# Loading of the per-group query/key stacks in attention: row pieces per DMA and the semaphore counts that follow

A Trainium2 kernel in raw Bass, reviewed for correctness before it was run.

## The reference

~~~python
import numpy as np
import jax
import jax.numpy as jnp
def _softmax(x, axis=-1):
    return jax.nn.softmax(x, axis=axis)
def _gelu(x):
    return jax.nn.gelu(x, approximate=True)
def _silu(x):
    return jax.nn.silu(x)
def _sigmoid(x):
    return jax.nn.sigmoid(x)
def _layernorm(x, axis=-1, eps=1e-05):
    m = jnp.mean(x, axis=axis, keepdims=True)
    v = jnp.var(x, axis=axis, keepdims=True)
    return (x - m) / jnp.sqrt(v + eps)
def _scatter_add(tgt, idx, src, axis=0):
    return tgt.at[idx].add(src)
def _segment_sum(src, seg, n):
    return jax.ops.segment_sum(src, seg, n)
kernel_name = 'mk_cond_seq_d1_seqx_r4_e9ce3f'
def setup_inputs(seed: int=0):
    np.random.seed(seed)
    _w = jnp.asarray
    def _rec_inputs():
        import jax
        import jax.numpy as jnp
        _rk = jax.random.key(seed)
        x = 1.648e-05 + 1 * jax.random.normal(jax.random.fold_in(_rk, 1), (2, 1024, 288), jnp.float32)
        _lenS = 1024 - jax.random.randint(jax.random.fold_in(_rk, 7), (2,), 0, max(1, 1024 // 4) + 1, jnp.int32)
        _lenS2 = 1024 - jax.random.randint(jax.random.fold_in(_rk, 8), (2,), 0, max(1, 1024 // 4) + 1, jnp.int32)
        cond_1152 = 0.00914911 + 1.00357 * jax.random.normal(jax.random.fold_in(_rk, 11), (2, 288), jnp.float32)
        return (x, cond_1152)
    x, cond_1152 = _rec_inputs()
    def _L0_cond_setup():
        import jax, jax.numpy as jnp
        import numpy as np
        NUM_HEADS = 16
        NUM_EXPERTS = 4
        TOP_K = 2
        LN_EPS = 1e-06
        def _ln(h):
            mu = jnp.mean(h, axis=-1, keepdims=True)
            var = jnp.var(h, axis=-1, keepdims=True)
            return (h - mu) * jax.lax.rsqrt(var + LN_EPS)
        def _modulate(h, shift, scale):
            return h * (1.0 + scale[:, None, :]) + shift[:, None, :]
        key = jax.random.key(seed)
        ks = jax.random.split(key, 12)
        B, N, C = (8, 256, 288)
        H = 4 * C
        E = NUM_EXPERTS
        s = 0.02
        return {'x': jax.random.normal(ks[0], (B, N, C), jnp.float32), 'c': jax.random.normal(ks[1], (B, C), jnp.float32), 'w_adaln': jax.random.normal(ks[2], (C, 6 * C), jnp.float32) * s, 'b_adaln': jnp.zeros((6 * C,), jnp.float32), 'w_qkv': jax.random.normal(ks[3], (C, 3 * C), jnp.float32) * s, 'b_qkv': jnp.zeros((3 * C,), jnp.float32), 'w_proj': jax.random.normal(ks[4], (C, C), jnp.float32) * s, 'b_proj': jnp.zeros((C,), jnp.float32), 'w_gate': jax.random.normal(ks[5], (C, E), jnp.float32) * s, 'w1': jax.random.normal(ks[6], (E, C, H), jnp.float32) * s, 'b1': jnp.zeros((E, H), jnp.float32), 'w2': jax.random.normal(ks[7], (E, H, C), jnp.float32) * s, 'b2': jnp.zeros((E, C), jnp.float32)}
    _L0_cond_all = _L0_cond_setup()
    _L0_cond_in = {k: v for k, v in _L0_cond_all.items() if k in ('w_adaln', 'b_adaln', 'w_qkv', 'b_qkv', 'w_proj', 'b_proj', 'w_gate', 'w1', 'b1', 'w2', 'b2')}
    del _L0_cond_all
    return {'x': x, 'cond_1152': cond_1152, 'L0_cond_w_adaln': _L0_cond_in['w_adaln'], 'L0_cond_b_adaln': _L0_cond_in['b_adaln'], 'L0_cond_w_qkv': _L0_cond_in['w_qkv'], 'L0_cond_b_qkv': _L0_cond_in['b_qkv'], 'L0_cond_w_proj': _L0_cond_in['w_proj'], 'L0_cond_b_proj': _L0_cond_in['b_proj'], 'L0_cond_w_gate': _L0_cond_in['w_gate'], 'L0_cond_w1': _L0_cond_in['w1'], 'L0_cond_b1': _L0_cond_in['b1'], 'L0_cond_w2': _L0_cond_in['w2'], 'L0_cond_b2': _L0_cond_in['b2']}
def reference(x, cond_1152, L0_cond_w_adaln, L0_cond_b_adaln, L0_cond_w_qkv, L0_cond_b_qkv, L0_cond_w_proj, L0_cond_b_proj, L0_cond_w_gate, L0_cond_w1, L0_cond_b1, L0_cond_w2, L0_cond_b2):
    import jax
    import jax.numpy as jnp
    def _L0_cond_ref(x, c, w_adaln, b_adaln, w_qkv, b_qkv, w_proj, b_proj, w_gate, w1, b1, w2, b2):
        import jax, jax.numpy as jnp
        import numpy as np
        NUM_HEADS = 16
        NUM_EXPERTS = 4
        TOP_K = 2
        LN_EPS = 1e-06
        def _ln(h):
            mu = jnp.mean(h, axis=-1, keepdims=True)
            var = jnp.var(h, axis=-1, keepdims=True)
            return (h - mu) * jax.lax.rsqrt(var + LN_EPS)
        def _modulate(h, shift, scale):
            return h * (1.0 + scale[:, None, :]) + shift[:, None, :]
        B, N, C = x.shape
        nh = NUM_HEADS
        hd = C // nh
        mod = jax.nn.silu(c) @ w_adaln + b_adaln
        sh_msa, sc_msa, g_msa, sh_mlp, sc_mlp, g_mlp = jnp.split(mod, 6, axis=-1)
        h = _modulate(_ln(x), sh_msa, sc_msa)
        qkv = (h @ w_qkv + b_qkv).reshape(B, N, 3, nh, hd).transpose(2, 0, 3, 1, 4)
        q, k, v = (qkv[0], qkv[1], qkv[2])
        attn = jax.nn.softmax(jnp.einsum('bhqd,bhkd->bhqk', q, k) * hd ** (-0.5), axis=-1)
        o = jnp.einsum('bhqk,bhkd->bhqd', attn, v).transpose(0, 2, 1, 3).reshape(B, N, C)
        o = o @ w_proj + b_proj
        x = x + g_msa[:, None, :] * o
        xn = _modulate(_ln(x), sh_mlp, sc_mlp)
        xf = xn.reshape(-1, C)
        gate_logits = xf @ w_gate
        topk_logits, topk_idx = jax.lax.top_k(gate_logits, TOP_K)
        gates = jax.nn.softmax(topk_logits, axis=-1)
        cw = jnp.sum(jax.nn.one_hot(topk_idx, NUM_EXPERTS, dtype=xf.dtype) * gates[..., None], axis=1)
        hmid = jax.nn.gelu(jnp.einsum('tc,ech->eth', xf, w1) + b1[:, None, :], approximate=True)
        eo = jnp.einsum('eth,ehc->etc', hmid, w2) + b2[:, None, :]
        moe = jnp.einsum('te,etc->tc', cw, eo).reshape(B, N, C)
        return x + g_mlp[:, None, :] * moe
    x = _L0_cond_ref(x, cond_1152, L0_cond_w_adaln, L0_cond_b_adaln, L0_cond_w_qkv, L0_cond_b_qkv, L0_cond_w_proj, L0_cond_b_proj, L0_cond_w_gate, L0_cond_w1, L0_cond_b1, L0_cond_w2, L0_cond_b2)
    return x
_drawn_inputs = setup_inputs
def setup_inputs(seed=0):
    import zlib
    import numpy as np
    out = dict(_drawn_inputs(seed))
    spreads = {'L0_cond_b_adaln': (0.0, 0.428),
     'L0_cond_b_qkv': (0.0, 0.8),
     'L0_cond_b_proj': (0.0, 0.339),
     'L0_cond_b1': (0.0, 0.8),
     'L0_cond_b2': (0.0, 0.525)}
    factors = {'L0_cond_w_qkv': 8.0,
     'L0_cond_w_proj': 5.351,
     'L0_cond_w_gate': 2.874,
     'L0_cond_w1': 2.695}
    for name, (base, spread) in spreads.items():
        noise = np.random.default_rng([zlib.crc32(name.encode()), seed]).standard_normal(out[name].shape)
        drawn = base * np.exp(spread * noise) if base else spread * noise
        out[name] = jnp.asarray(drawn.astype(out[name].dtype))
    for name, factor in factors.items():
        out[name] = (out[name] * factor).astype(out[name].dtype)
    return out
~~~

## The kernel before

This version passed the check below.

Parts that the change does not touch are left out, as marked.

~~~python
from contextlib import ExitStack
import concourse.bass as bass
from concourse import mybir
ALU = mybir.AluOpType
ACT = mybir.ActivationFunctionType
AX = mybir.AxisListType
F32 = mybir.dt.float32
F32R = mybir.dt.float32r
P = 128
B, N, C = 2, 1024, 288
T = B * N
NT = T // P
NH, HD = 16, 18
HP = 32
HA = HD + 1
GH = 4
NG = NH // GH
GG = B * NG
GC = GH * HD
HALF = N // 2
KT = N // P
QT = HALF // P
MOD = 6 * C
NE, H = 4, 1152
HT = H // P
CH = 512
NCH = T // CH
TCH = CH // P
EXPERT_WORDS = (3 + 2) * H + 2 * HT * C
REM = C - 2 * P
LN_EPS = 1e-6
SCALE = HD ** -0.5
SH_MSA, SC_MSA = 0, C
G_MSA, SH_MLP, SC_MLP, G_MLP = 0, C, 2 * C, 3 * C
PRODUCTS = [(0, 0, 0, 0), (0, 1, 0, 1), (0, 2, 0, 2), (0, 0, 1, 0), (0, 1, 1, 1), (1, 0, 0, 0), (1, 1, 0, 1)]
def f32(ap):
    return ap.bitcast(F32)
def split_weights(eng, hi, lo, raw, done):
    n = done[1]
    eng.tensor_copy(hi, raw).then_inc(done[0], 1)
    eng.wait_ge(done[0], n + 1)
    eng.tensor_tensor(lo, raw[:, 0:2], f32(hi[:, 0:2]), ALU.subtract).then_inc(done[0], 1)
    for i, q in enumerate((1, 3)):
        s = slice(q * HP, q * HP + REM)
        eng.wait_ge(done[0], n + 2 + i)
        eng.tensor_tensor(hi[s, 2], raw[s, 2], f32(hi[s, 2]), ALU.subtract).then_inc(done[0], 1)
    eng.wait_ge(done[0], n + 4)
def load_rows(eng, dst, w, sem):
    eng.dma_start(dst[:, 0:2], w[0:2 * P].rearrange("(k p) n -> p k n", p=P)).then_inc(sem, 16)
    for q in range(4):
        eng.dma_start(dst[q * HP:q * HP + REM, 2], w[2 * P:C]).then_inc(sem, 16)
LOADS = 5
def rounds(*stages, extra=None):
# ... lines 54 to 59 left out
def build_kernel(nc, x, cond, w_adaln, b_adaln, w_qkv, b_qkv, w_proj, b_proj, w_gate, w1, b1, w2, b2, out):
    outer = ExitStack()
    def sb(stack, name, shape, dt=F32):
        return stack.enter_context(nc.sbuf_tensor(name, shape, dt))
    def pb(stack, name, shape, dt=F32):
        return stack.enter_context(nc.psum_tensor(name, shape, dt))
    def sem(stack, name):
        return stack.enter_context(nc.semaphore(name))
    o_dram = nc.dram_tensor("o_scratch", (B, 2, P, QT, C), F32, kind="Internal").ap()
# ... lines 69 to 71 left out
    with outer:
# ... lines 73 to 81 left out
        with setup_and_attention:
            v_aug = sb(setup_and_attention, "v_aug", [P, NT, NH, HA])
            wqk = (sb(setup_and_attention, "wqk_raw", [P, 3, 2, GC]),
                   sb(setup_and_attention, "wqk_hi", [P, 3, 2, GH, HP], F32R),
                   sb(setup_and_attention, "wqk_lo", [P, 2, 2, GH, HP], F32R),
                   sb(setup_and_attention, "bqk", [P, GG, 2]),
                   sem(setup_and_attention, "w_ld"), sem(setup_and_attention, "w_split"),
                   sem(setup_and_attention, "bias_ld"))
            heads = HeadParts(nc, sb, sem, setup_and_attention, x_hi, x_lo, wqk)
            late.stage_in(heads.parts)
            setup(nc, sb, pb, sem, xt, cond, w_adaln, b_adaln, w_qkv, b_qkv, x_hi, x_lo, mod_late, ident, half_neg, v_aug,
                  wqk, heads, outputs_in.tiles)
            attention(nc, sb, pb, sem, w_qkv, ident, v_aug, wqk, heads, o_dram, late, outputs_in)
        experts(nc, sb, pb, sem, xt, ot, b2, mod_late, ident, half_neg, late, outputs_in)
class OutputTiles:
    BUFS = 4
# ... lines 98 to 108 left out
def split_tiles(flat, hi_tiles, lo_tiles, n, at):
    mid, end = at + hi_tiles * n, at + (hi_tiles + lo_tiles) * n
    return (flat[:, at:mid].rearrange("p (k n) -> p k n", k=hi_tiles),
            flat[:, mid:end].rearrange("p (k n) -> p k n", k=lo_tiles))
class LateWeights:
    PIECE = 3 * P
    PIECES = 6
    def __init__(self, nc, sb, sem, outer, w_proj, b_proj, w_gate, w1, b1, w2, stretch):
# ... lines 117 to 121 left out
        self.wg_lo = sb(outer, "wg_lo", [P, 2, NE], F32R)
        self.bp_raw = sb(outer, "bp_raw", [2 * HP, C])
        self.bp = sb(outer, "bp", [2 * HP, C], F32R)
        self.ones = sb(outer, "ones", [2 * HP, P], F32R)
        self.b1c = sb(outer, "b1c", [P, NE, HT])
        self.b1_ld = sem(outer, "b1_ld")
# ... lines 128 to 140 left out
    def add_place(self, flat):
        self.places.append((split_tiles(flat, 3, 2, H, 0), split_tiles(flat, HT, HT, C, 5 * H)))
    def stage_in(self, parts):
        words = f32(parts[:].rearrange("p a b n -> p (a b n)"))
        n = 3 * self.PIECE
        self.raw0 = [words[:, i * n:(i + 1) * n].rearrange("p (k n) -> p k n", k=3) for i in range(2)]
        self.wp_raw = words[:, 2 * n:2 * n + 3 * C].rearrange("p (k n) -> p k n", k=3)
        self.wg_raw = words[:, 2 * n + 3 * C:2 * n + 3 * (C + NE)].rearrange("p (k n) -> p k n", k=3)
    def raw(self, e, i):
        return self.raw0[i % 2] if e == 0 else self.w_raw[:, i % 2]
    def load_biases(self, eng):
        eng.dma_start(self.b1c[:], self.b1.rearrange("e (t p) -> p e t", p=P)).then_inc(self.b1_ld, 16)
    def load_projections(self, eng):
        eng.wait_ge(self.bp_zero, 1)
        for q in range(2):
            eng.dma_start(self.bp_raw[q * HP:q * HP + 1], self.b_proj.rearrange("(a n) -> a n", a=1))\
               .then_inc(self.bp_ld, 16)
        load_rows(eng, self.wp_raw, self.w_proj, self.wp_ld)
# ... lines 159 to 161 left out
    def split_projections(self, eng):
# ... lines 163 to 166 left out
        eng.wait_ge(self.bp_ok, 2)
        eng.tensor_tensor(self.bp[HP:HP + 1], self.bp_raw[HP:HP + 1], f32(self.bp[HP:HP + 1]), ALU.subtract)\
           .then_inc(self.bp_ok, 1)
        eng.wait_ge(self.bp_ok, 3)
# ... lines 171 to 176 left out
    def load_piece(self, eng, e, i):
# ... lines 178 to 181 left out
        if i < 3:
# ... lines 183 to 185 left out
            for q in range(4):
                eng.dma_start(buf[q * HP:q * HP + REM, 2], self.w1[e, 2 * P:C, c]).then_inc(self.piece_ld[i % 2], 16)
        else:
            r = slice((i - 3) * self.PIECE, (i - 2) * self.PIECE)
            eng.dma_start(buf[:, :, 0:C], self.w2[e, r].rearrange("(k p) n -> p k n", p=P))\
               .then_inc(self.piece_ld[i % 2], 16)
    def split_piece(self, pool, e, i):
        nc, (w1s, w2s), raw = self.nc, self.places[e % 2], self.raw(e, i)
        if i < 3:
            c = slice(i * self.PIECE, (i + 1) * self.PIECE)
            hi, lo = (w[:, :, c] for w in w1s)
        else:
            r = slice(3 * (i - 3), 3 * (i - 2))
            raw, hi, lo = raw[:, :, 0:C], w2s[0][:, r], w2s[1][:, r]
        loads = (LOADS, 2 * LOADS, 2 * LOADS + 1) if i % 2 == 0 else (LOADS, LOADS + 1, LOADS + 2)
        pool.wait_ge(self.piece_ld[i % 2], 16 * (loads[2] * e + loads[i // 2]))
        nc.gpsimd.tensor_copy(hi, raw).then_inc(self.piece_hi, 1)
        pool.wait_ge(self.piece_hi, self.PIECES * e + i + 1)
        if i >= 3:
            nc.gpsimd.tensor_tensor(lo, raw, f32(hi), ALU.subtract).then_inc(self.piece_ok, 1)
            return
        steps = 6 * e + 2 * i
        nc.gpsimd.tensor_tensor(lo, raw[:, 0:2], f32(hi[:, 0:2]), ALU.subtract).then_inc(self.piece_step, 1)
        pool.wait_ge(self.piece_step, steps + 1)
        nc.gpsimd.tensor_tensor(hi[HP:2 * HP, 2], raw[HP:2 * HP, 2], f32(hi[HP:2 * HP, 2]), ALU.subtract)\
          .then_inc(self.piece_step, 1)
        pool.wait_ge(self.piece_step, steps + 2)
        nc.gpsimd.tensor_tensor(hi[3 * HP:P, 2], raw[3 * HP:P, 2], f32(hi[3 * HP:P, 2]), ALU.subtract)\
          .then_inc(self.piece_ok, 1)
        pool.wait_ge(self.piece_ok, self.PIECES * e + i + 1)
def load_group_weights(sp, w_qkv, wqk_raw, w_ld, g):
    c = (g % NG) * GC
    for k in range(2):
        sp.dma_start(wqk_raw[:, k], w_qkv[k * P:(k + 1) * P, 0:2 * C]
                     .rearrange("p (a n) -> p a n", a=2)[:, :, c:c + GC]).then_inc(w_ld, 16)
    for q in range(4):
        sp.dma_start(wqk_raw[q * HP:q * HP + REM, 2], w_qkv[2 * P:C, 0:2 * C]
                     .rearrange("p (a n) -> p a n", a=2)[:, :, c:c + GC]).then_inc(w_ld, 16)
def split_group_weights(eng, wqk, g):
    wqk_raw, wqk_hi, wqk_lo, _, w_ld, w_split, _ = wqk
    eng.wait_ge(w_ld, 16 * 6 * (g + 1))
    hi = wqk_hi[:, :, :, :, 0:HD].rearrange("p k a h d -> p (k a) h d")
    lo = wqk_lo[:, :, :, :, 0:HD].rearrange("p k a h d -> p (k a) h d")
    raw = wqk_raw[:].rearrange("p k a (h d) -> p (k a) h d", d=HD)
    eng.tensor_copy(hi, raw).then_inc(w_split, 1)
    eng.wait_ge(w_split, 4 * g + 1)
    eng.tensor_tensor(lo, raw[:, 0:4], f32(hi[:, 0:4]), ALU.subtract).then_inc(w_split, 1)
    for i, q in enumerate((1, 3)):
        r = slice(q * HP, q * HP + REM)
        eng.wait_ge(w_split, 4 * g + 2 + i)
        eng.tensor_tensor(hi[r, 4:6], raw[r, 4:6], f32(hi[r, 4:6]), ALU.subtract).then_inc(w_split, 1)
    eng.wait_ge(w_split, 4 * g + 4)
class HeadParts:
    Q_LO, Q_HI, K_HI, K_LO = range(4)
    def __init__(self, nc, sb, sem, stack, x_hi, x_lo, wqk):
        self.nc, self.x, self.wqk = nc, (x_hi, x_lo), wqk
        self.parts = sb(stack, "parts", [P, 4, 2, HALF], F32R)
        self.proj_f = sb(stack, "proj_f", [P, 2, HALF])
        self.stacks = [sb(stack, "stack0", [3 * HP, GH, 2, 2, HALF], F32R)]
        self.proj_mm = sem(stack, "proj_mm")
        self.proj_ok = sem(stack, "proj_ok")
        self.parts_ok = sem(stack, "parts_ok")
        self.stack_ld = [sem(stack, f"stack_ld{h}") for h in range(GH)]
    def multiply(self, g, u, bank):
        nc, half, a = self.nc, u // 2, u % 2
        tok = (g // NG) * N + half * HALF
        for i, (xs, xk, ws, wk) in enumerate(PRODUCTS):
            w = self.wqk[1 + ws][:, wk, a].rearrange("p h d -> p (h d)")
            mm = nc.tensor.matmul(bank[:], w, self.x[xs][:, xk, tok:tok + HALF], start=(i == 0), stop=(i == 6))
        mm.then_inc(self.proj_mm, 1)
    def high(self, act, g, u, bank):
        half, a = u // 2, u % 2
        act.wait_ge(self.proj_mm, 4 * g + u + 1)
        if u == 0 and g >= 1:
            for h in range(GH):
                act.wait_ge(self.stack_ld[h], 48 * g)
        self.nc.scalar.activation(self.parts[:, (self.Q_HI, self.K_HI)[a], half], bank[:], ACT.Identity,
                                  bias=self.wqk[3][:, g, a:a + 1])
    def whole(self, act, g, u, bank):
        n, a = 4 * g + u, u % 2
        if n >= 2:
            act.wait_ge(self.parts_ok, n - 1)
        self.nc.scalar.activation(self.proj_f[:, u % 2], bank[:], ACT.Identity, bias=self.wqk[3][:, g, a:a + 1])\
            .then_inc(self.proj_ok, 1)
    def low(self, pool, g, u):
        half, a = u // 2, u % 2
        pool.wait_ge(self.proj_ok, 4 * g + u + 1)
        pool.tensor_tensor(self.parts[:, (self.Q_LO, self.K_LO)[a], half], self.proj_f[:, u % 2],
                           f32(self.parts[:, (self.Q_HI, self.K_HI)[a], half]), ALU.subtract).then_inc(self.parts_ok, 1)
    def load_stack(self, sp, g):
        sp.wait_ge(self.parts_ok, 4 * (g + 1))
        n = HP if g < 2 else HA
        kinds = (slice(self.Q_HI, self.K_HI + 1), slice(self.Q_HI, self.K_LO + 1, 2), slice(self.Q_LO, self.K_HI + 1, 2))
        for h in range(GH):
            for q, kind in enumerate(kinds):
                sp.dma_start(f32(self.stacks[g % 2][q * HP:q * HP + n, h]).rearrange("p a b n -> p a (b n)"),
                             f32(self.parts[h * HP:h * HP + n, kind]).rearrange("p a b n -> p a (b n)"))\
                  .then_inc(self.stack_ld[h], 16)
def setup(nc, sb, pb, sem, xt, cond, w_adaln, b_adaln, w_qkv, b_qkv, x_hi, x_lo, mod_late, ident, half_neg, v_aug,
          wqk, heads, h):
    ctx = ExitStack()
    KC, KN = 96, 3
    wqk_raw, wqk_hi, wqk_lo, bqk, w_ld, w_split, bias_ld = wqk
    with ctx:
        mod_early = sb(ctx, "mod_early", [P, B, 2 * C])
        x_in = sb(ctx, "x_in", [P, NT, C])
        cond_t = sb(ctx, "cond_t", [KC, KN, B])
        sig = sb(ctx, "sig", [KC, KN, B])
        silu = sb(ctx, "silu", [KC, KN, B])
        silu_b = sb(ctx, "silu_b", [KC + 1, KN, B, P])
        wa = sb(ctx, "wa", [KC + 1, KN, MOD])
        bv = sb(ctx, "bv", [P, C])
        wv_raw = sb(ctx, "wv_raw", [P, 3, C])
        wv_hi = sb(ctx, "wv_hi", [P, 3, C], F32R)
        wv_lo = sb(ctx, "wv_lo", [P, 2, C], F32R)
        stats = sb(ctx, "stats", [P, NT, 6])
        mv = sb(ctx, "mv", [P, NT, 2])
        veps = sb(ctx, "veps", [P, NT])
        rstd = sb(ctx, "rstd", [P, NT])
        shift = sb(ctx, "shift", [P, NT])
        xn = sb(ctx, "xn", [P, 2, C])
        xm = sb(ctx, "xm", [P, 2, C])
        mod_ps = [pb(ctx, f"mod_ps{i}", [P, 512]) for i in range(3)]
        t_ps = [pb(ctx, f"t_ps{i}", [P, 3, P]) for i in range(3)]
        v_ps = [pb(ctx, f"v_ps{i}", [P, 512]) for i in range(2)]
        x_ld = [sem(ctx, f"x_ld{i}") for i in range(NT // 4)]
        bias_zero = sem(ctx, "bias_zero")
        cond_ld = sem(ctx, "cond_ld")
        wa_ld = [sem(ctx, f"wa_ld{i}") for i in range(2)]
        bv_ld = sem(ctx, "bv_ld")
        wv_ld = sem(ctx, "wv_ld")
        const_ok = sem(ctx, "const_ok")
        wv_ok = sem(ctx, "wv_ok")
        exp_ok = sem(ctx, "exp_ok")
        silu_step = sem(ctx, "silu_step")
        silu_ok = sem(ctx, "silu_ok")
        mod_mm = sem(ctx, "mod_mm")
        mod_ok = sem(ctx, "mod_ok")
        scale_ok = sem(ctx, "scale_ok")
        stat_ok = sem(ctx, "stat_ok")
        mv_ok = sem(ctx, "mv_ok")
        veps_ok = sem(ctx, "veps_ok")
        rstd_ok = sem(ctx, "rstd_ok")
# ... lines 329 to 338 left out
        MOD_BLOCKS = [(b, j) for b in range(B) for j in (1, 0)] + [(b, j) for b in range(B) for j in range(2, 6)]
        EARLY = 2 * C
        UNITS_AT = (9, 11, 13, 15)
        block = ctx.enter_context(nc.Block())
        @block.sync
        def _(sp):
# ... lines 345 to 356 left out
            for h in range(GH):
                for a in range(2):
                    for b in range(B):
                        sp.dma_start(bqk[h * HP:h * HP + HD, b * NG:(b + 1) * NG, a],
                                     b_qkv[a * C:(a + 1) * C].rearrange("(g h d) -> h d g", h=GH, d=HD)[h])\
                          .then_inc(bias_ld, 16)
            sp.wait_ge(w_split, 4)
            load_group_weights(sp, w_qkv, wqk_raw, w_ld, 1)
            heads.load_stack(sp, 0)
        @block.gpsimd
        def _(pool):
# ... lines 368 to 389 left out
            def first_group(r):
# ... lines 391 to 395 left out
                if r - 2 in UNITS_AT:
                    heads.low(pool, 0, UNITS_AT.index(r - 2))
            rounds((2, add_shift), extra=first_group)
        @block.scalar
        def _(act):
# ... lines 401 to 418 left out
            def first_group(r):
                if r - 1 in UNITS_AT:
                    u = UNITS_AT.index(r - 1)
                    if u == 0:
                        act.wait_ge(bias_ld, 16 * 16)
                    heads.high(act, 0, u, mod_ps[u % 2])
                    heads.whole(act, 0, u, mod_ps[u % 2])
            rounds((5, high_part), (3, remainder), (0, normalise), extra=first_group)
        @block.vector
        def _(dve):
            nc.vector.memset(silu_b[KC:KC + 1, KN - 1], 1.0).then_inc(silu_ok, 1)
            nc.vector.memset(v_aug[:, :, :, HD:HA], 1.0)
            dve.wait_ge(exp_ok, 1)
            nc.vector.tensor_scalar(sig[:], sig[:], 1.0, None, ALU.add).then_inc(silu_step, 1)
# ... lines 433 to 456 left out
            def modulation(i):
                b, j = MOD_BLOCKS[i]
                dve.wait_ge(mod_mm, i + 1)
                dst = mod_early[:, b, j * C:(j + 1) * C] if j < 2 else mod_late[:, b, (j - 2) * C:(j - 1) * C]
                nc.vector.tensor_scalar(dst, mod_ps[i % 3][:, 0:C], 1.0 if j in (1, 4) else 0.0, None, ALU.add)\
                  .then_inc(mod_ok, 1)
            for t in range(KT):
# ... lines 464 to 478 left out
            def low_parts(t):
                s = slice(t * P, (t + 1) * P)
                dve.wait_ge(hi_ok, t + 1)
                nc.vector.tensor_tensor(x_lo[:, :, s], t_ps[t % 3][:, 0:2], f32(x_hi[:, 0:2, s]), ALU.subtract)
                nc.vector.tensor_tensor(x_hi[2 * HP:P, 2, s], t_ps[t % 3][2 * HP:P, 2], f32(x_hi[2 * HP:P, 2, s]),
                                        ALU.subtract).then_inc(lo_ok, 1)
            def values(t):
                dve.wait_ge(v_mm, t + 1)
                nc.vector.tensor_tensor(v_aug[:, t, :, 0:HD], v_ps[t % 2][:, 0:C].rearrange("p (h d) -> p h d", d=HD),
                                        bv[:].rearrange("p (h d) -> p h d", d=HD), ALU.add).then_inc(v_ok, 1)
            def beside(r):
                if 2 * B + r < len(MOD_BLOCKS):
# ... lines 491 to 502 left out
        def _(pe):
# ... lines 504 to 534 left out
            def beside(r):
                if 2 * B + r < len(MOD_BLOCKS):
                    modulation(2 * B + r)
                if r in UNITS_AT:
# ... lines 539 to 542 left out
                    if u >= 2:
                        pe.wait_ge(heads.proj_ok, u - 1)
                    pe.wait_ge(lo_ok, QT * (u // 2 + 1))
                    heads.multiply(0, u, mod_ps[u % 2])
            rounds((11, values), (4, transposes), extra=beside)
STEPS = 2 * KT
MAXIMA = GH * QT
LATE = 4
WIDE = 3
AHEAD = 24
def plan(g):
# ... lines 554 to 558 left out
    if g == 0:
# ... lines 560 to 562 left out
        for u, st in enumerate((1, 3, 6, 8)):
            proj[st] = [(2, u)]
    else:
        outs[1], outs[11], rows[2] = [(g - 1, 1)], [(g, 0)], [(g, 1)]
        spread(g, 2 * MAXIMA - LATE, 0, (2, 2))
        if g + 1 < GG:
            spread(g + 1, 0, 2, (2, 2, 2, 2, 2, 2, 2, 2, 2, 2, 2, 2, 2, 2))
            rows[10] = [(g + 1, 0)]
        if g + 2 < GG:
            for u, st in enumerate((4, 6, 8, 13)):
                proj[st] = [(g + 2, u)]
    return tiles, proj, rows, outs
def attention(nc, sb, pb, sem, w_qkv, ident, v_aug, wqk, heads, o_dram, late, outputs_in):
    ctx = ExitStack()
    with ctx:
        wqk_raw, _, _, _, w_ld, w_split, _ = wqk
        proj_mm, proj_ok, parts_ok, stack_ld = heads.proj_mm, heads.proj_ok, heads.parts_ok, heads.stack_ld
        rows_dram = nc.dram_tensor("rows_scratch", (GG, 2, 2, GH * QT, P), F32, kind="Internal").ap()
        heads.stacks.append(sb(ctx, "stack1", [3 * HP, GH, 2, 2, HALF], F32R))
        stack = heads.stacks
        negmax = sb(ctx, "negmax", [P, 2, 2, GH * QT])
        rows_hi = sb(ctx, "rows_hi", [GH * QT, 2, P], F32R)
# ... lines 585 to 587 left out
        rsum = sb(ctx, "rsum", [P, 2, QT * GH])
        o_norm = sb(ctx, "o_norm", [P, 2, QT * GH, HD])
        s_ps = [pb(ctx, f"s_ps{i}", [P, HALF]) for i in range(2)]
        m_ps = [pb(ctx, f"m_ps{i}", [P, N]) for i in range(2)]
# ... lines 592 to 608 left out
        def four_banks(g, st):
            return g == GG - 1 and st >= WIDE
        def score_bank(g, st, h):
            return m_ps[h - 2][:, 0:HALF] if four_banks(g, st) and h >= 2 else s_ps[h % 2][:]
        block = ctx.enter_context(nc.Block())
        def max_tile(m):
            return m // MAXIMA, (m // QT) % GH, m % QT
        @block.sync
        def _(sp):
            def load_w(g):
                if g < GG:
                    sp.wait_ge(w_split, 4 * g)
                    load_group_weights(sp, w_qkv, wqk_raw, w_ld, g)
            def load_stack(g):
                if g >= 2:
                    sp.wait_ge(score_mm, 64 * (g - 1))
                heads.load_stack(sp, g)
            def load_rows_of_max(g, half):
                n, s = 2 * g + half, g % 2
                sp.wait_ge(rows_step, 2 * (n + 1))
                for part, rows in enumerate((rows_hi, rows_lo)):
                    sp.dma_start(rows_dram[g, half, part], f32(rows[:, half])).then_inc(rows_st[half], 16)
                sp.wait_ge(rows_st[half], 32 * (g + 1))
                for part, q in enumerate((0, 2)):
                    sp.dma_start(f32(stack[s][q * HP + HD:q * HP + HA, :, 0, half]),
                                 rows_dram[g, half, part].rearrange("(a h t) n -> a h (t n)", a=1, h=GH))\
                      .then_inc(rows_ld[half], 16)
            def store(g, half):
                n = 2 * g + half
                sp.wait_ge(out_ok, n + 1)
                c = (g % NG) * GC
                sp.dma_start(o_dram[g // NG, half, :, :, c:c + GC],
                             o_norm[:, half].rearrange("p (t h) d -> p t (h d)", h=GH)).then_inc(out_st[half], 16)
            load_w(2)
            load_rows_of_max(0, 0)
            for g in range(GG):
                if g + 1 < GG:
                    load_stack(g + 1)
                if g == 0:
                    load_rows_of_max(0, 1)
                else:
                    load_rows_of_max(g, 1)
                    store(g - 1, 1)
                if g == 2:
                    late.load_biases(sp)
                if g == GG - 2:
                    for h in range(GH):
                        sp.wait_ge(stack_ld[h], 48 * GG)
                    late.load_projections(sp)
                    for i in (0, 1):
                        late.load_piece(sp, 0, i)
                if g == GG - 1:
                    for i in (4, 5):
                        late.load_piece(sp, 0, i)
                if g + 1 < GG:
                    load_rows_of_max(g + 1, 0)
                store(g, 0)
                if g == GG - 2:
                    for i in (2, 3):
                        late.load_piece(sp, 0, i)
                load_w(g + 3)
            for half in range(2):
                sp.wait_ge(out_st[half], 16 * (GG - 1))
            for t in range(outputs_in.BUFS):
                outputs_in.load(sp, t)
            store(GG - 1, 1)
        @block.gpsimd
        def _(pool):
            def split_w(g):
                if g < GG:
                    pool.wait_ge(proj_mm, 4 * g)
                    split_group_weights(pool, wqk, g)
            split_w(1)
            late.clear_bias_rows(nc.gpsimd)
            for u in range(4):
                heads.low(pool, 1, u)
            split_w(2)
            for g in range(GG):
                for st in range(STEPS):
                    for unit in plan(g)[1][st]:
                        heads.low(pool, *unit)
                        if unit[1] == 3:
                            split_w(unit[0] + 1)
            pool.wait_ge(proj_mm, 4 * GG)
            late.split_projections(nc.gpsimd)
            for i in range(late.PIECES):
                late.split_piece(pool, 0, i)
        @block.scalar
        def _(act):
            act.sem_inc(exp_free, 2)
            def out_of_bank(g, half):
                n = 2 * g + half
                act.wait_ge(pv_free, 2 + 16 * g + KT * (half + 1))
# ... lines 702 to 704 left out
            for u in range(4):
                heads.high(act, 1, u, misc)
                heads.whole(act, 1, u, misc)
            for g in range(GG):
                for st in range(STEPS):
                    units = plan(g)[1][st - 1] if st >= 1 else []
                    for unit in units:
                        heads.high(act, *unit, misc)
                    for h in range(GH):
                        n = 64 * g + 4 * st + h
                        if h == 1:
                            for unit in units:
                                heads.whole(act, *unit, misc)
                        if h == 2:
                            if st == 0 and g >= 1:
# ... lines 720 to 725 left out
                        nc.scalar.activation(probs[:, st % 2, h], score_bank(g, st, h), ACT.Exp, scale=SCALE)\
                          .then_inc(exp_free, 1)
            out_of_bank(GG - 1, 1)
        @block.vector
        def _(dve):
# ... lines 731 to 745 left out
                nc.vector.tensor_tensor(rows_lo[:, half], misc[0:GH * QT, 0:P], f32(rows_hi[:, half]),
                                        ALU.subtract).then_inc(rows_step, 1)
            def normalise(g, half):
                n = 2 * g + half
                o = misc[:].rearrange("p (t c) -> p t c", c=HP)
                dve.wait_ge(out_mm, n + 1)
                nc.vector.reciprocal(rsum[:, half], o[:, :, HD]).then_inc(rsum_ok, 1)
                dve.wait_ge(rsum_ok, n + 1)
                if g >= 1:
                    dve.wait_ge(out_st[half], 16 * g)
                nc.vector.tensor_tensor(o_norm[:, half], o[:, :, 0:HD],
                                        rsum[:, half].unsqueeze(2).broadcast_to([P, QT * GH, HD]),
                                        ALU.mult).then_inc(out_ok, 1)
            for m in range(MAXIMA):
                maximum(0, m)
            rows(0, 0)
            for m in range(MAXIMA, AHEAD):
                maximum(0, m)
            for g in range(GG):
                for tiles, _, row_turns, out_turns in zip(*plan(g)):
                    for tile in tiles:
                        maximum(*tile)
                    for turn in row_turns:
                        rows(*turn)
                    for turn in out_turns:
                        normalise(*turn)
            normalise(GG - 1, 1)
        @block.tensor
        def _(pe):
            pe.sem_inc(pv_free, 2)
            last_use = [None]
            def take_misc(next_use):
                if last_use[0] is not None:
                    s, v = last_use[0]
                    pe.wait_ge(s, v)
                last_use[0] = next_use
            def project(g, u):
                take_misc((proj_ok, 4 * g + u + 1))
                if u == 0:
                    pe.wait_ge(w_split, 4 * (g + 1))
                heads.multiply(g, u, misc)
            def maximum(g, m):
                half, h, qt = max_tile(m)
                n, s = 32 * g + m, g % 2
                if half == 0 and qt == 0:
                    pe.wait_ge(stack_ld[h], 48 * (g + 1))
                pe.wait_ge(max_free, n + 1)
                for kh in range(2):
                    mm = nc.tensor.matmul(m_ps[m % 2][:, kh * HALF:(kh + 1) * HALF],
                                          stack[s][:, h, 0, half, qt * P:(qt + 1) * P], stack[s][:, h, 1, kh],
                                          start=True, stop=True)
                mm.then_inc(max_mm, 1)
            def rows(g, half):
                n = 2 * g + half
                take_misc((rows_step, 2 * (n + 1)))
                pe.wait_ge(max_free, 2 + 32 * g + 16 * (half + 1))
                nc.tensor.transpose(misc[0:GH * QT, 0:P], negmax[:, half, g % 2], ident[:]).then_inc(rows_mm, 1)
            def outputs(g, half):
                n = 2 * g + half
                take_misc((out_ok, n + 1))
                pe.wait_ge(o_evac, n + 1)
                for t in range(QT):
                    mm = nc.tensor.transpose(misc[:, t * P:(t + 1) * P], o_sb[:, half, t * P:(t + 1) * P], ident[:])
                mm.then_inc(out_mm, 1)
            def scores(g, st, heads):
                half, kt, s = st // KT, st % KT, g % 2
                if kt == 0:
                    pe.wait_ge(rows_ld[half], 32 * (g + 1))
                for h in heads:
                    n = 64 * g + 4 * st + h
                    if not four_banks(g, st) or (st == WIDE and h < 2):
                        pe.wait_ge(exp_free, n + 1)
                    elif st == WIDE:
                        pe.wait_ge(max_free, 2 + 32 * GG)
                    else:
                        pe.wait_ge(exp_free, n - 1)
                    nc.tensor.matmul(score_bank(g, st, h), stack[s][:, h, 1, kt // QT, (kt % QT) * P:(kt % QT + 1) * P],
                                     stack[s][:, h, 0, half], start=True, stop=True).then_inc(score_mm, 1)
            def values(g, st):
                half, kt = st // KT, st % KT
                pe.wait_ge(exp_free, 2 + 64 * g + 4 * (st + 1))
                if kt == 0:
                    n = 2 * g + half
                    if isinstance(n, int) and n == 0:
                        pe.wait_ge(zero_ok, 1)
                    else:
                        pe.wait_ge(o_evac, n)
                tile = (g // NG) * KT + kt
                for h in range(GH):
                    mm = nc.tensor.matmul(o_ps[h * HP:h * HP + HA], v_aug[:, tile, (g % NG) * GH + h],
                                          probs[:, st % 2, h], start=(kt == 0), stop=(kt == KT - 1))
                mm.then_inc(pv_free, 1)
# ... lines 838 to 842 left out
            for m in range(MAXIMA, AHEAD):
                maximum(0, m)
            for g in range(GG):
                for st, (tiles, units, row_turns, out_turns) in enumerate(zip(*plan(g))):
                    if four_banks(g, st):
# ... lines 848 to 870 left out
                    for unit in units:
                        project(*unit)
            values(GG - 1, STEPS - 1)
            outputs(GG - 1, 1)
def experts(nc, sb, pb, sem, xt, ot, b2, mod_late, ident, half_neg, late, outputs_in):
    ctx = ExitStack()
    x1_dram = nc.dram_tensor("x1_scratch", (P, NT, C), F32, kind="Internal").ap()
# ... lines 878 to 889 left out
def between(nc, sb, pb, sem, xt, outputs_in, b2, x_hi, x_lo, mod_late, ident, half_neg, x1_dram, b2b,
            b2_ld, gate_ps, late):
    ctx = ExitStack()
    DEEP = 6
    with ctx:
# ... lines 895 to 933 left out
        def _(sp):
            def load(t):
                if t >= 4:
                    sp.wait_ge(to_mm, t - 3)
                    if t == KT:
                        for half in range(2):
                            sp.wait_ge(outputs_in.stored[half], 16 * GG)
                    outputs_in.load(sp, t)
            def load_x(t):
# ... lines 943 to 973 left out
        def _(act):
            def remainder(src, buf):
                rem = src[:, buf, 2 * P:C].unsqueeze(1).broadcast_to([P, 3, REM])
                return nc.scalar.copy(src[:, buf, C:3 * P].rearrange("p (q c) -> p q c", q=3), rem)
            def attn_remainder(t):
                outputs_in.wait(act, t)
# ... lines 980 to 999 left out
        def _(dve):
            def attn_low(t):
                dve.wait_ge(ohi_ok, t + 1)
                nc.vector.tensor_tensor(ot_lo[:, t % 3], to_ps[t % 3][:, 0:2], f32(ot_hi[:, t % 3, 0:2]), ALU.subtract)
                nc.vector.tensor_tensor(ot_hi[2 * HP:P, t % 3, 2], to_ps[t % 3][2 * HP:P, 2],
                                        f32(ot_hi[2 * HP:P, t % 3, 2]), ALU.subtract).then_inc(olo_ok, 1)
            def gate(t):
                dve.wait_ge(y_mm, t + 1)
# ... lines 1008 to 1026 left out
            def x_low(t):
                s = slice(t * P, (t + 1) * P)
                dve.wait_ge(hi_ok, t + 1)
                nc.vector.tensor_tensor(x_lo[:, :, s], tx_ps[t % 2][:, 0:2], f32(x_hi[:, 0:2, s]), ALU.subtract)
                nc.vector.tensor_tensor(x_hi[2 * HP:P, 2, s], tx_ps[t % 2][2 * HP:P, 2], f32(x_hi[2 * HP:P, 2, s]),
                                        ALU.subtract).then_inc(lo_ok, 1)
            rounds((16, x_low), (9, variance_and_centre), (8, mean_and_variance), (7, moments),
# ... lines 1034 to 1072 left out
def mixture(nc, sb, pb, sem, ot, x_hi, x_lo, mod_late, x1_dram, b2b, b2_ld, gate_ps, late, rows):
    ctx = ExitStack()
    RING = 3
    LAG = 2
    assert HT % RING == 0
    with ctx:
# ... lines 1079 to 1083 left out
        OUT = 4
# ... lines 1085 to 1123 left out
        def chunks(eng, e, body):
            if e < NE - 1:
                with eng.Fori(0, NCH) as c:
                    body(c, c + NCH * e)
            else:
                for c in range(NCH):
                    body(c, c + NCH * e)
# ... lines 1131 to 1288 left out
_INS = ["x", "cond_1152", "L0_cond_w_adaln", "L0_cond_b_adaln", "L0_cond_w_qkv", "L0_cond_b_qkv", "L0_cond_w_proj",
        "L0_cond_b_proj", "L0_cond_w_gate", "L0_cond_w1", "L0_cond_b1", "L0_cond_w2", "L0_cond_b2"]
def kernel(**inputs):
# ... lines 1292 to 1296 left out
    for name in _INS:
        a = np.ascontiguousarray(inputs[name])
        arrays[f"in_{name}"] = a
        args.append(nc.dram_tensor(f"in_{name}", a.shape, mybir.dt.from_np(a.dtype), kind="ExternalInput").ap())
    out = nc.dram_tensor("out", (B, N, C), F32, kind="ExternalOutput").ap()
# ... lines 1302 to 1305 left out
~~~

## The change

From the third head group on, each stack load moved 19 rows, a prime count that spreads badly over the DMA engines. The change cuts the copy into a 16-row piece and a 2-row piece covering the 18 head dimensions, and leaves row HD of the stack as the first two groups' full 32-row loads set it up. The helpers `stack_loads` and `stack_count` give the new cumulative semaphore totals, and every wait on `stack_ld` uses them.

~~~diff
--- before.py
+++ after.py
@@ -257,9 +257,9 @@
         half, a = u // 2, u % 2
         act.wait_ge(self.proj_mm, 4 * g + u + 1)
         if u == 0 and g >= 1:
             for h in range(GH):
-                act.wait_ge(self.stack_ld[h], 48 * g)
+                act.wait_ge(self.stack_ld[h], self.stack_count(g - 1))
         self.nc.scalar.activation(self.parts[:, (self.Q_HI, self.K_HI)[a], half], bank[:], ACT.Identity,
                                   bias=self.wqk[3][:, g, a:a + 1])
     def whole(self, act, g, u, bank):
         n, a = 4 * g + u, u % 2
@@ -271,17 +271,23 @@
         half, a = u // 2, u % 2
         pool.wait_ge(self.proj_ok, 4 * g + u + 1)
         pool.tensor_tensor(self.parts[:, (self.Q_LO, self.K_LO)[a], half], self.proj_f[:, u % 2],
                            f32(self.parts[:, (self.Q_HI, self.K_HI)[a], half]), ALU.subtract).then_inc(self.parts_ok, 1)
+    STACK_PIECES = ((0, HD - 2), (HD - 2, HD))
+    def stack_loads(self, g):
+        return 48 if g < 2 else 96
+    def stack_count(self, g):
+        return sum(self.stack_loads(i) for i in range(g + 1))
     def load_stack(self, sp, g):
         sp.wait_ge(self.parts_ok, 4 * (g + 1))
-        n = HP if g < 2 else HA
+        pieces = ((0, HP),) if g < 2 else self.STACK_PIECES
         kinds = (slice(self.Q_HI, self.K_HI + 1), slice(self.Q_HI, self.K_LO + 1, 2), slice(self.Q_LO, self.K_HI + 1, 2))
         for h in range(GH):
             for q, kind in enumerate(kinds):
-                sp.dma_start(f32(self.stacks[g % 2][q * HP:q * HP + n, h]).rearrange("p a b n -> p a (b n)"),
-                             f32(self.parts[h * HP:h * HP + n, kind]).rearrange("p a b n -> p a (b n)"))\
-                  .then_inc(self.stack_ld[h], 16)
+                for lo, hi in pieces:
+                    sp.dma_start(f32(self.stacks[g % 2][q * HP + lo:q * HP + hi, h]).rearrange("p a b n -> p a (b n)"),
+                                 f32(self.parts[h * HP + lo:h * HP + hi, kind]).rearrange("p a b n -> p a (b n)"))\
+                      .then_inc(self.stack_ld[h], 16)
 def setup(nc, sb, pb, sem, xt, cond, w_adaln, b_adaln, w_qkv, b_qkv, x_hi, x_lo, mod_late, ident, half_neg, v_aug,
           wqk, heads, h):
     ctx = ExitStack()
     KC, KN = 96, 3
@@ -652,9 +658,9 @@
                 if g == 2:
                     late.load_biases(sp)
                 if g == GG - 2:
                     for h in range(GH):
-                        sp.wait_ge(stack_ld[h], 48 * GG)
+                        sp.wait_ge(stack_ld[h], heads.stack_count(GG - 1))
                     late.load_projections(sp)
                     for i in (0, 1):
                         late.load_piece(sp, 0, i)
                 if g == GG - 1:
@@ -787,9 +793,9 @@
             def maximum(g, m):
                 half, h, qt = max_tile(m)
                 n, s = 32 * g + m, g % 2
                 if half == 0 and qt == 0:
-                    pe.wait_ge(stack_ld[h], 48 * (g + 1))
+                    pe.wait_ge(stack_ld[h], heads.stack_count(g))
                 pe.wait_ge(max_free, n + 1)
                 for kh in range(2):
                     mm = nc.tensor.matmul(m_ps[m % 2][:, kh * HALF:(kh + 1) * HALF],
                                           stack[s][:, h, 0, half, qt * P:(qt + 1) * P], stack[s][:, h, 1, kh],
~~~

## The check

The check is the build for the chip, then a run in the instruction-level simulator with its race detector on. The run must end, and the outputs must be finite and agree with the reference within bounds. The ways it can end:

A. it passes
B. a data race: two accesses to the same memory (SBUF, PSUM or DRAM) that nothing orders, a PSUM bank conflict among them
C. a semaphore race: a wait that different increments can meet, or an increment or clear that is not ordered with a wait and can change what the wait sees
D. deadlock or hang: instructions wait on each other for ever, whether the build finds the cycle, the simulator stops, or the run times out
E. NaN or inf turns up in an output or on the way
F. wrong values: finite, but they differ from the reference by more than the check allows
G. a read of memory that was never written or still holds another tile's data, or an access out of bounds
H. the build refuses the kernel: no space, an operand or instruction that the hardware rules do not allow, or a check of the builder such as low-precision accumulation
I. the chip stops the program with an error

## The review, before the run

**Semaphore counts.** Per head, groups 0 and 1 add 3·16 = 48, and later groups add 3·2·16 = 96. `stack_count` therefore gives 48, 96, 192, 288, 384, 480, 576, 672. The three visible waits agree:
- ACT before overwriting `parts` uses `stack_count(g - 1)`.
- PE `maximum` uses `stack_count(g)`.
- SP before reusing `parts` as staging uses `stack_count(GG - 1)`.

Two groups' loads cannot be in flight on one `stack_ld[h]`. Load g+1 needs `parts_ok` 4(g+2), whose producer GpSimd waited on `proj_ok` from ACT, which first waited for `stack_count(g)`. So no partial total can satisfy a wait.

**Spread over engines.** By the Trainium skill's page "DMA: Bandwidth & Descriptors", the engine count of these loads, issued from SP, must divide the outer dimension. 19 rows give 1 engine and 16 rows give 16, so the motive is sound.

**Shapes and names.** Both sides of each DMA are [rows, 2, 1024] after the rearrange. In PE's `maximum`, `heads` is the closure object; only `scores` shadows it. `STACK_PIECES` is a plain class-level tuple. Safe.

**Ordering on the stack.** Rewriting rows 0–17 for group g still waits for `score_mm` 64(g-1), which covers all scores of g-2. The row-18 DMA of group g follows that wait on SP, and follows the maxima through `rows_step`. PE waited on `rows_ld` for g-2 before reading row 18. No new unordered pair.

**Uninitialised reads.** Rows 18–31 were written by the 32-row loads of groups 0 and 1, one per stack. Safe.

**Contents of row HD: the least trustworthy place.** The old `n = ... HA` included row 18. That row has two halves with different lives.
- The key half must be a constant (taken as 1, from the bias padding, whose setup is not shown). It never changes.
- The query half is overwritten every group by `load_rows_of_max`, at `stack[s][q * HP + HD:q * HP + HA, :, 0, half]`.

The old reload returned the query half to zero before `maximum`, which contracts all 96 rows. After the change, `maximum` for g ≥ 2 sees the row left by g-2.

With r_g the stored row and m_g the true row maximum, r_g = -(m_g + r_{g-2}). The largest exponent then becomes SCALE times:
- g=0: 0
- g=2: m0
- g=4: m2 - m0
- g=6: m4 - m2 + m0

Odd groups follow the same pattern. The offset is constant over the keys of a query, so the normalised softmax is algebraically unchanged. What is lost is the bound: `exp` no longer tops out at 1.

**Magnitudes.**
- `w_qkv` has spread 0.16. With the modulation, the varying part of each q and k component has spread about 3, and the fixed part about 1.5.
- A query's scaled scores have spread about 10 over keys, so the maximum over 1024 keys is about 32, varying by about 8 between queries.
- g=2 and g=3 peak near 65. g=4 and g=5 stay within about ±50. Neither overflows nor underflows.
- g=6 and g=7 combine three maxima: mean 32, spread about 14. Over 1024 queries that reaches about 77 in a typical head slot.
- Head-level offsets of about 5 to 6 over eight slots push the worst near 88–89.

fp32 `exp` overflows at 88.7. The PV sum, with weighted values of magnitude about 10, overflows near 86.5. One such query makes inf in `probs` or the PSUM output. The reciprocal of an infinite sum is 0, and inf·0 is NaN, which projection and layernorm then spread over that token. The estimate sits close to the limit, so a pass through shift invariance remains possible.

**Numerics otherwise.** The stale row uses the same hi/lo split, so precision stays near fp32. A gating flip from the extra rounding is unlikely.

Chances: A 0.30, B 0.02, C 0.01, D 0.01, E 0.55, F 0.09, G 0.01, H 0.01, I 0.00.

Forecast: E

## The result

The version produced NaN or inf.

~~~text
NonfiniteError: o_ps has 1 nonfinite elements, 0.00152587890625%
~~~

## The repair

A later version passed the same check. Against the failing version:

~~~diff
--- before.py
+++ after.py
@@ -266,19 +266,19 @@
         if n >= 2:
             act.wait_ge(self.parts_ok, n - 1)
         self.nc.scalar.activation(self.proj_f[:, u % 2], bank[:], ACT.Identity, bias=self.wqk[3][:, g, a:a + 1])\
             .then_inc(self.proj_ok, 1)
     def low(self, pool, g, u):
         half, a = u // 2, u % 2
         pool.wait_ge(self.proj_ok, 4 * g + u + 1)
         pool.tensor_tensor(self.parts[:, (self.Q_LO, self.K_LO)[a], half], self.proj_f[:, u % 2],
                            f32(self.parts[:, (self.Q_HI, self.K_HI)[a], half]), ALU.subtract).then_inc(self.parts_ok, 1)
-    STACK_PIECES = ((0, HD - 2), (HD - 2, HD))
+    STACK_PIECES = ((0, HA - 3), (HA - 3, HA))
     def stack_loads(self, g):
         return 48 if g < 2 else 96
     def stack_count(self, g):
         return sum(self.stack_loads(i) for i in range(g + 1))
     def load_stack(self, sp, g):
         sp.wait_ge(self.parts_ok, 4 * (g + 1))
         pieces = ((0, HP),) if g < 2 else self.STACK_PIECES
         kinds = (slice(self.Q_HI, self.K_HI + 1), slice(self.Q_HI, self.K_LO + 1, 2), slice(self.Q_LO, self.K_HI + 1, 2))
         for h in range(GH):
~~~

## Why

**The lines.** The failing version loads stacks from the third group on with `STACK_PIECES = ((0, HD - 2), (HD - 2, HD))`. These are rows 0–15 and 16–17 of each 32-row quadrant. The version before copied `HA` = 19 rows, so row `HD` = 18 was no longer refreshed.

That row changes during each group. `load_rows_of_max` writes the shift into its query half, at `stack[s][q * HP + HD:q * HP + HA, :, 0, half]`, for quadrants 0 and 2. Both quadrants hold `K_HI` as their key part, and row 18 of the key half acts as the factor one. The set-up of that padding is left out above.

**The order of events.**
1. Groups 0 and 1 load all 32 rows, each into its own stack. Their maxima see a query row that adds nothing, and their own shifts are then written into row 18.
2. Group 2 reuses stack 0. Only rows 0–17 are rewritten, so row 18 still holds group 0's shift.
3. PE's `maximum` contracts all 96 rows, through `stack[s][:, h, 0, half, qt * P:(qt + 1) * P]`. The maximum it finds is m2 + r0 rather than m2.
4. The new shift r2 = -(m2 + r0) replaces r0. The scores then peak at m2 + r2 = -r0 = m0, not at 0.

In general r_g = -(m_g + r_{g-2}), and the peak for group g is -r_{g-2}. This gives m0 for group 2, m2 - m0 for group 4 and m4 - m2 + m0 for group 6; the odd groups behave alike. Softmax does not change under such a shift, but `exp` is no longer bounded by about one.

**The message.** The line that allocates `o_ps` is left out above, but its use in `values` implies `GH` · `HP` = 128 partitions. With `HALF` = 512 columns it has 65536 elements, and 1/65536 is 0.00152587890625 %, as printed.

One element is informative. An infinite probability that reached `o_ps` would have spoilt all 19 rows of its head and query: 18 value rows and the row of ones. So no infinite probability had reached `o_ps` when the run stopped. Some were close enough to the fp32 limit, about e^88.7, that a single sum of probability times value went past it.

**The repair.** `STACK_PIECES = ((0, HA - 3), (HA - 3, HA))` gives rows 0–15 and 16–18. Row 18 again comes from `parts` for every group, before that group's maxima and before its own shift is written. The recurrence is broken and the peak returns to about 0. This removes the cause rather than hiding it, because the shift is again the true row maximum.

The order needs no new wait. `load_stack` follows `score_mm` 64(g-1). The maxima follow `stack_ld`, and the shift follows the maxima through `rows_step`.

**Not involved.** `stack_loads`, `stack_count` and the three waits that use them are the same in the passing version. So is the cut into two pieces: two increments of 16, one per piece, make 32 per quadrant and 96 per head.

**Not settled.** The message names no group, head or query, so which term of the recurrence overflowed is unknown. Nor is it shown whether the element is a value row or the row of ones. A value row is likelier, since values above one overflow first.

## On a chip

The same harm should occur on a chip. The Trainium skill's page "TensorE: Matmul & The Clock Gate" says matmul accumulates in fp32 into PSUM, so a sum past the fp32 range cannot be held there either; the page does not say what value an overflow leaves. That rests on the page and the code's arithmetic; no chip run is shown.

## The review in hindsight

The review found the fault and forecast E. The deciding step was to split row `HD` into two halves with different lives, instead of accepting that the first full load had set the row up. From that it wrote r_g = -(m_g + r_{g-2}) and saw that shift invariance keeps the quotient but loses the bound.

It then compared two limits: `exp` itself at 88.7, and the PV sum lower, near 86.5. The single bad element fits the second.

Its text singles out groups 6 and 7 as the place of the overflow and says groups 2 to 5 do not reach it. The message neither confirms nor refutes that. The magnitudes were rough estimates near the limit, which the review said itself and reflected in 0.30 for a pass.

## What to carry to other kernels

When a copy is narrowed, list the rows it no longer touches and ask who else writes them between two copies; a "constant" row may be constant in one half only. If a stale term that is the same for all keys of a query enters a maximum but not the scores from which that maximum is subtracted, softmax stays the same algebraically but the exponent loses its bound. Write the recurrence over the groups that share the buffer and compare its peak with the fp32 limit, for the weighted sum as well as for `exp`. The tensor named in the message can tell an overflowing sum from an infinite input.
